# A change to a kernel

A Trainium2 kernel in raw Bass. Each change is traced through the code before it is run; then its result is given, and at the end why.

## The inputs

From the reference program:

~~~python
kernel_name = 'mk_flamingo_gated_d1_seqx_r2_8a8de3'
~~~

The reference program's inputs, by name, type and shape:

~~~text
x: float32 [8, 224, 2048]
ctx_1024: float32 [8, 750, 512]
mask_SxS2_ff0: float32 [224, 750]
g_xattn: float32 [1]
g_ffn: float32 [1]
L0_ffn_Wq: float32 [64, 2048]
L0_ffn_Wr: float32 [48, 64]
L0_ffn_aux_keys: float32 [512, 64]
L0_ffn_aux_values: float32 [512, 2048]
L0_ffn_Wvd: float32 [128, 2048]
L0_ffn_Wvu: float32 [2048, 128]
L0_ffn_Wu1: float32 [512, 2048]
L0_ffn_bu1: float32 [512]
L0_ffn_Wu2: float32 [1, 512]
L0_ffn_bu2: float32 [1]
L0_ffn_gate_w1: float32 []
L0_ffn_gate_bias: float32 []
L0_ffn_log_rel: float32 [512]
~~~

## The kernel

This version passes the check below. Parts that the changes do not touch are left out, as marked.

~~~python
from contextlib import ExitStack
import concourse.bass as bass
from concourse import mybir
ALU = mybir.AluOpType
ACT = mybir.ActivationFunctionType
AX = mybir.AxisListType
F32 = mybir.dt.float32
BF16 = mybir.dt.bfloat16
BATCH, SEQ, HID = 8, 224, 2048
CTX, CDIM = 750, 512
HEADS, KV = 32, 8
REP = HEADS // KV
D = HID // HEADS
GW = REP * D
TOP = 128
REST = SEQ - TOP
QUAD = TOP // REP
NB = REST // QUAD
NCH = 6
CW = 768
LAST = CTX - 5 * 128
MAIN = 512
MID = CTX - MAIN
GROUPS = BATCH * KV
PAIRS = GROUPS // 2
UNITS = REP + NB
NU = GROUPS * UNITS
EPS = 1e-5
BOT, RDIM, NSLOT, TOPK, VB, F1 = 64, 48, 512, 8, 128, HID // 4
KC = HID // 128
ROWS = BATCH * SEQ
TILES = ROWS // 128
B_TILES = TILES - BATCH
TAU_LOW, TAU_HIGH, EARLY_EXIT = 0.5, 2.0, 0.05
STAGE_SLOTS = 3
LATE_STATS = {1: (4, 5), 2: (6, 7), 3: (8, 9), 4: (10, 11), 5: (12, 13)}
EARLY = 3
EARLY_AT = GROUPS - 1 - 4 * EARLY
LOG_STEP = 6
Z_HALVED = 5
WVU_PIECES = range(4, 8)
FINISH = {8: (0, 1), 9: (2, 3), 10: (4, 5), 11: (6, 7), 12: (8, 9), 13: (10,), 14: (11, 12, 13)}
GATES = (range(0, 7), range(7, 9), range(9, 10), range(10, 11), range(11, 12), range(12, 13))
ONE_EXP_CAP = 80.0
EULER = 2.718281828459045
RING = 3
QUARTERED = 4
def high(ap):
    return ap.bitcast(BF16)[..., 1::2]
def chunk_rows(c):
    return LAST if c == NCH - 1 else 128
def evac_on_dve(n):
    return False
def evacs_before(n, on_dve):
    whole, part = divmod(n, UNITS)
    return sum(whole + (1 if m < part else 0) for m in range(UNITS) if evac_on_dve(m) == on_dve)
def flamingo_block(nc, x_top, x_rest, k_t, v_rows, mask, g_x, av_t, wvd_t, w1_t, wq_t, wr, wr_rows_in, keys_t, log_rel, rel, b1, w2, wvu_t,
                   scalars, spill, out):
    with ExitStack() as ctx:
        def sb(name, shape, dt=F32):
            return ctx.enter_context(nc.sbuf_tensor(name, shape, dt))
        def pb(name, shape):
            return ctx.enter_context(nc.psum_tensor(name, shape, F32))
        def sem(name):
            return ctx.enter_context(nc.semaphore(name))
        ident = sb("ident", [128, 128])
        ones = sb("ones", [128, 128])
        tanh_gx = sb("tanh_gx", [128, 1])
# ... lines 69 to 71 left out
        mv_rest = sb("mv_rest", [QUAD, NB, 2])
        quad = sb("quad", [128, 128])
        own_mv = sb("own_mv", [128, NB, 2])
        own_dev = sb("own_dev", [128, NB])
        own_sq = sb("own_sq", [128, NB])
        own_sum = sb("own_sum", [128, NB])
        ln_mv = sb("ln_mv", [128, 1 + NB, 2])
        ln_ve = sb("ln_ve", [128, 1 + NB])
        ln_half = sb("ln_half", [128, 1 + NB])
# ... lines 81 to 113 left out
        KEEP = BATCH * HID + KC * F1 + KC * F1 // 2 + 2 * KC * BOT + 2 * NSLOT
        SHARED = 23368
        arena = sb("arena", [128, KEEP + SHARED])
        used = {"keep": 0, "attention": KEEP, "ffn": KEEP}
        def carve(phase, shape, dt=F32):
# ... lines 119 to 131 left out
            elif len(shape) == 5:
                ap = ap.rearrange("p (a b c d) -> p a b c d", a=shape[1], b=shape[2], c=shape[3])
            return ap
        xa = carve("keep", [128, BATCH, HID])
        w1_raw = carve("keep", [128, KC, F1])
# ... lines 137 to 144 left out
        wvu_lo = arena[:, wq_at:wq_at + HID // 2].bitcast(BF16)
        mask_sb = carve("attention", [128, 1 + NB, CTX])
        s_sb = carve("attention", [128, RING, CW])
        p_sb = carve("attention", [128, RING, CW])
        p_lo = carve("attention", [128, RING, CW], BF16)
        xn_top = carve("attention", [128, 2, 2 * GW])
        xn_rest = carve("attention", [128, NB, KV * D])
        k_raw = carve("attention", [128, 2, CTX])
        k_lo = carve("attention", [128, 2, CTX], BF16)
        v_raw = carve("attention", [128, 2, NCH, D])
        v_hi = carve("attention", [128, 2, NCH, D + 1], BF16)
        v_lo = carve("attention", [128, 2, NCH, D], BF16)
        q_t = carve("attention", [128, 2, 2, UNITS, 128], BF16)
        xb = carve("attention", [128, 3, NB, KV * D])
# ... lines 159 to 165 left out
        wvd_stage = slots[:, :, 2 * NSLOT:2 * NSLOT + 2 * VB].rearrange("p s (k n) -> p s k n", k=2)
        v2_lo = keys_raw[:, 0:2 * VB].bitcast(BF16).rearrange("p (m n) -> p m n", m=4)
        w_lo = keys_raw[:, 2 * VB:4 * VB].bitcast(BF16).rearrange("p (m n) -> p m n", m=4)
        v2 = carve("ffn", [128, 4, VB])
        b1_rows = carve("ffn", [128, F1])
        w2_rows = carve("ffn", [128, F1])
        w_rows = carve("ffn", [128, NSLOT])
        w_t = carve("ffn", [128, 4, 128])
        z_cat = carve("ffn", [128, TILES, 2, 128], BF16)
        v2_hi = carve("ffn", [128, 4, VB], BF16)
        carve("ffn", [128, 8])
        q_aug = carve("ffn", [128, 128])
        q_cat = carve("ffn", [128, 128], BF16)
        rel_rows = carve("ffn", [128, NSLOT])
        q_tmp = carve("ffn", [128, BOT])
        q_rows = carve("ffn", [128, BOT])
        g_rows = carve("ffn", [128, F1])
        wvu = carve("ffn", [128, HID])
        psum = pb("psum", [128, 8, 512])
        flat_ps = psum[:, :, :].rearrange("p b n -> p (b n)")
        mix_ps = psum[:, 6:8, :]
        def score_at(n):
            return 0 if n % 2 == 0 else 2 * 512 - MID
        def score_cols(n, main):
            if n % 2 == 0:
                return slice(0, MAIN) if main else slice(MAIN, CTX)
            return slice(MID, CTX) if main else slice(0, MID)
        def turned_at(n):
            return 3 * 512 + n % 2 * CW
        def main_chunks(n):
            return range(0, 4) if n % 2 == 0 else range(2, NCH)
        def mid_chunks(n):
            return range(4, NCH) if n % 2 == 0 else range(0, 2)
        consts_set = sem("consts_set")
        ident_ready = sem("ident_ready")
        pads_zero = sem("pads_zero")
        v_ones_set = sem("v_ones_set")
        gx_loaded = sem("gx_loaded")
        gx_tanh = sem("gx_tanh")
        mask_loaded = sem("mask_loaded")
        mask_rest_loaded = sem("mask_rest_loaded")
        quad_set = sem("quad_set")
        own_merged = sem("own_merged")
        own_averaged = sem("own_averaged")
        own_step = sem("own_step")
        own_spread = sem("own_spread")
        rest_joined = sem("rest_joined")
        rest_widened = sem("rest_widened")
        top_loaded = [sem(f"top_loaded{b}") for b in range(BATCH)]
        rest_loaded = [sem(f"rest_loaded{i}") for i in range(3)]
        top_summed = sem("top_summed")
        rest_summed = sem("rest_summed")
        rest_gathered = sem("rest_gathered")
        rest_merged = sem("rest_merged")
# ... lines 220 to 238 left out
        scored = sem("scored")
        maxed = sem("maxed")
        exped = sem("exped")
        turned = sem("turned")
        evac_a = sem("evac_a")
        evac_v = sem("evac_v")
        p_split = sem("p_split")
        valued = sem("valued")
# ... lines 247 to 319 left out
        def place(k):
            window, m = divmod(k, UNITS)
            return window, m
        def turned_slot(n):
            u, m = n // UNITS % 2, n % UNITS
            if m < REP:
                return m % 2, (0 if u == 0 else 5) + m // 2
            return u, 2 + (m - REP)
        def turn_range(window):
            return range(0, 4) if window % 2 == 0 else range(4, 7)
        FIRST_TURNS = (range(0, 2), range(2, 5), range(5, 7))
        FIRST_BANK = (1, 0, 1)
        def queries_before(pair):
            return 4 * pair + 2 if pair else 0
        def evac_wait(eng, n):
            if evac_on_dve(n):
                eng.wait_ge(evac_v, evacs_before(n + 1, True))
            else:
                eng.wait_ge(evac_a, evacs_before(n + 1, False))
        def rows_of(t):
            return xa[:, t, :] if t < BATCH else x2b[:, t - BATCH, :]
        def finish_part(t, i):
            tiles = FINISH.get(t, ())
            if len(tiles) == 1:
                return (tiles[0], i // 2) if i % 2 == 0 else None
            return (tiles[i // 4], i % 4) if tiles else None
        ORDER = [u for t in sorted(FINISH) for u in FINISH[t]]
        def parts_before(u, n):
            return 4 * ORDER.index(u) + n
        TAIL = FINISH[TILES]
        TAIL_SEQ = (7, 0, 1, 3, 4, 5, 2, 7, 0, 1, 3, 4)
        TAIL_BANKS = {(u, n): TAIL_SEQ[4 * i + n] for i, u in enumerate(TAIL) for n in range(4)}
        def tail_user(u, n):
            at = 4 * TAIL.index(u) + n
            users = [k for k in range(at) if TAIL_SEQ[k] == TAIL_SEQ[at]]
            return users[-1] if users else None
        def aux_ps(u, n):
            return psum[:, TAIL_BANKS.get((u, n), 7), :]
        FIRST = -2 * UNITS
        TO_CLOSE = 2
        @block.sync
        def _(sp):
            def load_rest(b):
                sp.dma_start(xb[:, b % 3], x_rest[b]).then_inc(rest_loaded[b % 3], 16)
            def load_top(b):
                sp.dma_start(xa[:, b, :], x_top[b]).then_inc(top_loaded[b], 16)
            def load_k(g):
                for part in range(2):
                    sp.dma_start(k_raw[D * part:D * part + D, g % 2, :], k_t[g]).then_inc(k_loaded[g % 2], 16)
            def load_v(g):
                sp.dma_start(v_raw[:, g % 2], v_rows[g].rearrange("p (c d) -> p c d", c=NCH)).then_inc(v_loaded[g % 2], 16)
            def gather_rest(b):
                sp.wait_ge(rest_summed, b + 1)
                for r in range(REP):
                    sp.dma_start(gathered[:, :, r, :], stats_rest[QUAD * r:QUAD * r + QUAD]).then_inc(rest_gathered, 16)
            def spread_rest(b):
                sp.wait_ge(rest_merged, b)
                for r in range(REP):
                    sp.dma_start(ln_mv[QUAD * r:QUAD * r + QUAD, 1:1 + NB, :], mv_rest[:]).then_inc(rest_spread, 16)
            def spill_rest(b):
                sp.wait_ge(x_added, KV * (b + 1))
                for r in range(REP):
                    for j in range(NB):
                        at = b * REST + j * QUAD
                        sp.dma_start(spill[at:at + QUAD].rearrange("i (g r d) -> i g r d", g=KV, r=REP)[:, :, r, :],
                                     xb[QUAD * r:QUAD * r + QUAD, b % 3, j].rearrange("i (g d) -> i g d", g=KV)).then_inc(spilled[b % 3], 16)
# ... lines 386 to 421 left out
            def load_piece(i):
                slot = i % STAGE_SLOTS
                sp.dma_start(av_stage[:, slot], av_t[i]).then_inc(v2_loaded[slot], 16)
                sp.dma_start(wvd_stage[:, slot], wvd_t[i]).then_inc(v2_loaded[slot], 16)
# ... lines 426 to 452 left out
        def _(pool):
            pool.memset(ident[:, :], 0.0).then_inc(consts_set, 1)
            pool.wait_ge(consts_set, 1)
            pool.affine_select(out=ident[:, :], in_=ident[:, :], compare_op=ALU.not_equal, fill=1.0,
# ... lines 457 to 464 left out
            pool.wait_ge(consts_set, 2)
            pool.memset(quad[:, :], 0.0).then_inc(quad_set, 1)
            for q in range(REP):
                pool.wait_ge(quad_set, q + 1)
# ... lines 469 to 471 left out
            def root(i, cols):
                if i == 0:
                    pool.wait_ge(top_merged, 1)
                elif i == 1:
                    pool.wait_ge(rest_joined, 1)
                else:
                    pool.wait_ge(rest_spread, 16 * REP * (i - 1))
                    pool.wait_ge(top_merged, i)
                pool.tensor_scalar(ln_ve[:, cols], ln_mv[:, cols, 1], EPS, float(D), ALU.add, ALU.mult).then_inc(ln_ve_done, 1)
            def factors(i, cols):
                pool.wait_ge(ln_ve_done, i + 1)
# ... lines 483 to 490 left out
                pool.wait_ge(ln_scale_done, 2 * i + 1)
                pool.tensor_tensor(ln_neg[:, cols], ln_mv[:, cols, 0], ln_scale[:, cols], ALU.mult).then_inc(ln_scale_done, 1)
                pool.wait_ge(ln_scale_done, 2 * i + 2)
                pool.tensor_tensor(ln_bias[:, cols], ln_neg[:, cols], ln_minus[:, cols], ALU.mult).then_inc(ln_done, 1)
            def split_k(g):
                pool.wait_ge(k_loaded[g % 2], 32 * (g // 2 + 1))
                if g >= 2:
                    pool.wait_ge(scored, UNITS * (g - 1))
                pool.tensor_tensor(k_lo[:, g % 2, :], k_raw[:, g % 2, :], high(k_raw[:, g % 2, :]),
                                   ALU.subtract).then_inc(k_split, 1)
            steps = [0]
            def small(ins):
                steps[0] += 1
                ins.then_inc(small_step, 1)
                pool.wait_ge(small_step, steps[0])
            def root2(first, last):
                cols = slice(first, last)
                pool.wait_ge(mv2_done, last)
                small(pool.tensor_tensor(ga[:, cols], mv_all[:, cols, 1], eps_col[:, cols], ALU.add))
                pool.tensor_tensor(rstd_all[:, cols], ga[:, cols], half_col[:, cols], ALU.pow).then_inc(rstd2_done, last - first)
            whole = slice(0, 1 + NB)
            top_col, rest_cols = slice(0, 1), slice(1, 1 + NB)
# ... lines 513 to 522 left out
            for k in range(FIRST, NU):
                window, m = place(k)
                n = k + 2
                if 0 <= n < NU:
                    evac_wait(pool, n)
                    pool.tensor_tensor(p_lo[:, n % RING, :], p_sb[:, n % RING, :], high(p_sb[:, n % RING, :]),
                                       ALU.subtract).then_inc(p_split, 1)
# ... lines 530 to 560 left out
            def split_w(t):
                pool.wait_ge(w_t_ready, t + 1)
                if t > Z_HALVED:
                    pool.wait_ge(z_summed, t)
                pool.tensor_tensor(w_lo, w_t, high(w_t), ALU.subtract).then_inc(w_split, 1)
# ... lines 566 to 594 left out
            def sigmoid(cols):
                small(pool.tensor_scalar(gb[:, cols], ga[:, cols], ONE_EXP_CAP, None, ALU.min))
                small(pool.tensor_tensor(ga[:, cols], euler[:, cols], gb[:, cols], ALU.pow))
                small(pool.tensor_scalar(gb[:, cols], ga[:, cols], 1.0, None, ALU.add))
                small(pool.tensor_tensor(ga[:, cols], gb[:, cols], minus_one[:, cols], ALU.pow))
# ... lines 600 to 621 left out
            def column(i):
                return last_col[:, i:i + 1]
            pool.wait_ge(weighed, TILES)
            small(pool.tensor_tensor(ga[:, u:u + 1], wsum_all[:, u:u + 1], one, ALU.pow))
# ... lines 626 to 639 left out
        def _(act):
# ... lines 641 to 643 left out
            def norm_top(pair):
                b, at = pair // 4, pair % 4 * 2 * GW
                act.wait_ge(ln_done, b + 2 if b else 1)
                act.activation(xn_top[:, pair % 2, :], xa[:, b, at:at + 2 * GW], ACT.Identity, bias=ln_bias[:, 0:1],
                               scale=ln_scale[:, 0:1]).then_inc(top_normed, 1)
            def norm_rest(b, j):
                act.wait_ge(ln_done, b + 2)
                act.activation(xn_rest[:, j, :], xb[:, b % 3, j, :], ACT.Identity, bias=ln_bias[:, 1 + j:2 + j],
                               scale=ln_scale[:, 1 + j:2 + j]).then_inc(rest_normed, 1)
            def round_h(t, j):
                act.wait_ge(h_turned, 4 * t + j + 1)
                if t >= 1:
                    act.wait_ge(w1_quarter, 4 * (t - 1) + j + 1)
                act.activation(h_hi[:, j], psum[:, j % 2, :].rearrange("p (k n) -> p k n", k=4), ACT.Copy).then_inc(h_hi_done, 1)
            def round_q(bank, pair, half, turns, count):
                act.wait_ge(q_turned, count)
                act.activation(q_t[D * half:D * half + D, pair % 2, half, turns[0]:turns[-1] + 1, :],
                               mix_ps[D * half:D * half + D, bank, 0:128 * len(turns)].rearrange("p (t n) -> p t n", n=128),
                               ACT.Copy).then_inc(q_hi_done, 1)
            def round_first(i):
                for half in range(2):
                    round_q(FIRST_BANK[i], 0, half, FIRST_TURNS[i], i + 1)
            norm_top(0)
            round_first(0)
            for k in range(FIRST, NU):
                window, m = place(k)
                n = k + 2
                if 0 <= n < NU and not evac_on_dve(n):
                    act.wait_ge(turned, n + 1)
                    act.activation(p_sb[:, n % RING, :], flat_ps[:, turned_at(n):turned_at(n) + CW], ACT.Copy).then_inc(evac_a, 1)
                n = k + 4
                if 0 <= n < NU:
                    act.wait_ge(maxed, n + 1)
                    act.activation(s_sb[:, n % RING, 0:CTX], s_sb[:, n % RING, 0:CTX], ACT.Exp, bias=neg_max[:, n % 4, :],
                                   scale=-1.0).then_inc(exped, 1)
                g = window + 1
                if m == 0 and 0 <= g < GROUPS:
                    act.wait_ge(v_loaded[g % 2], 16 * (g // 2 + 1))
                    if g >= 2:
                        act.wait_ge(valued, UNITS * (g - 1))
                    else:
                        act.wait_ge(v_ones_set, 1)
                    act.activation(v_hi[:, g % 2, :, 0:D], v_raw[:, g % 2], ACT.Copy).then_inc(v_hi_done, 1)
                pair = window // 2 + 1
                if m == 4 and 1 <= pair < PAIRS:
                    act.wait_ge(q_turned, window + 4)
                if k in (-3, -2):
                    round_first(k + 4)
                later = (window - 3) // KV + 1
                if m == 6 and window >= 1:
                    if window % KV in (1, 2):
# ... lines 695 to 701 left out
                if window == 2 and m == 2:
                    act.wait_ge(small_loaded, 80)
                    act.activation(tanh_gf[:, :], scal[:, 0:1], ACT.Tanh).then_inc(gf_tanh, 1)
                    act.activation(keys_hi[:, :], keys_raw, ACT.Copy, scale=float(BOT) ** -0.5).then_inc(keys_hi_done, 1)
                if window == 3 and m == 2:
                    act.wait_ge(weights_loaded, 16)
                    act.activation(wq_cat[:, :, 0:BOT], wq_raw, ACT.Copy).then_inc(wq_hi_done, 1)
                if k in (NU - 4, NU - 3):
                    round_h(0, k - (NU - 4))
            def base(u):
                act.wait_ge(base_ready, 1)
                act.activation(rows_of(u), rows_of(u), ACT.Identity, bias=base_bias[:, u:u + 1],
                               scale=base_scale[:, u:u + 1]).then_inc(base_done, 1)
            def query_lo(t):
                act.wait_ge(query_quarter, 4 * t + 4)
                if t >= 1:
                    act.wait_ge(q_joined, t)
                act.activation(q_tmp, psum[:, 3, BOT:2 * BOT], ACT.Copy).then_inc(q_half, 1)
            def store_quarter(u, n):
                act.wait_ge(y_added, parts_before(u, n + 1))
                act.dma_start(out[u, :, 512 * n:512 * n + 512], rows_of(u)[:, 512 * n:512 * n + 512]).then_inc(out_stored, 16)
            def query_hi(t):
                act.wait_ge(q_ready, t + 1)
                if t >= 1:
                    act.wait_ge(routed, t)
                act.activation(q_cat[0:BOT, :], q_aug[0:BOT, :], ACT.Copy).then_inc(q_cat_hi, 1)
            def gelu(t):
                act.wait_ge(preact_done, t + 1)
                act.activation(g_rows, g_rows, ACT.Gelu_apprx_tanh).then_inc(gelu_done, 1)
            def weigh(t):
                act.wait_ge(selected, t + 1)
                act.activation(w_rows, w_rows, ACT.Exp, bias=neg_top[:, :], scale=-1.0, accum_out=wsum_all[:, t:t + 1]).then_inc(weighed, 1)
            def copy_w(t):
                act.wait_ge(w_turned, t + 1)
                act.activation(w_t, psum[:, 6, :].rearrange("p (m n) -> p m n", m=4), ACT.Copy).then_inc(w_t_ready, 1)
            def round_z(t):
                act.wait_ge(z_summed, t + 1)
                act.activation(z_cat[:, t, 0, :], psum[:, 6, 0:128], ACT.Copy).then_inc(z_ready, 1)
            round_h(0, 2)
            round_h(0, 3)
            act.wait_ge(rk_summed, 1)
            act.wait_ge(spilled[(BATCH - 3) % 3], 16 * REP * NB * ((BATCH - 3) // 3 + 1))
            act.activation(g_rows[0:RDIM, :], psum[0:RDIM, 5, :], ACT.Copy, scale=float(RDIM) ** -0.5).then_inc(rk_ready, 1)
            round_h(1, 0)
            act.wait_ge(route_summed, 1)
            act.activation(rk_aug[0:BOT, :], psum[0:BOT, 4, :], ACT.Copy).then_inc(tables_ready, 1)
            round_h(1, 1)
            round_h(1, 2)
            query_lo(0)
            query_hi(0)
            for t in range(1, TILES):
                if t + 1 <= TILES:
                    round_h(t, 3)
                if t == 1:
                    act.wait_ge(v2_piece, KC // 2)
                    act.activation(v2, psum[:, 6, :].rearrange("p (m n) -> p m n", m=4), ACT.Copy).then_inc(v2_ready, 1)
                if t == 1:
                    weigh(0)
# ... lines 760 to 793 left out
        def _(pe):
            pe.wait_ge(ident_ready, 1)
            def turn_first(i):
                pe.wait_ge(top_normed, 1)
                if i == 1:
                    pe.wait_ge(rest_first, NB)
                if i == 2:
                    pe.wait_ge(q_split, 2)
                turn_rows(0, FIRST_TURNS[i], FIRST_BANK[i])
            def turn_q(window):
                pair = window // 2 + 1
                if pair == 1:
                    pe.wait_ge(top_second, 1)
                else:
                    pe.wait_ge(top_normed, pair)
                if pair >= 4:
                    pe.wait_ge(rest_normed, NB * (pair // 4 - 1) + (2 if pair % 4 == 0 and window % 2 == 0 else NB))
                if window == 0:
                    pe.wait_ge(rest_widened, NB)
                    pe.wait_ge(q_split, 6)
                if window >= 1:
                    pe.wait_ge(x_added, window)
                turn_rows(pair, turn_range(window), (window + 1) % 2)
            def turn_rows(pair, turns, bank):
                at = pair % 4 * 2 * D
                for i, turn in enumerate(turns):
                    if turn < 2:
                        src = xn_top[:, pair % 2, turn * 128:turn * 128 + 128]
                    elif turn < 2 + NB:
                        src = xn_rest[:, turn - 2, at:at + 2 * D]
                    else:
                        src = xn_top[:, pair % 2, GW + (turn - 5) * 128:GW + (turn - 5) * 128 + 128]
                    mm = pe.transpose(mix_ps[:, bank, i * 128:(i + 1) * 128], src, ident[:, :])
                mm.then_inc(q_turned, 1)
            def score_main(n):
                g, m = n // UNITS, n % UNITS
                pair = g // 2
                half, turn = turned_slot(n)
                if m == 0:
                    pe.wait_ge(k_split, g + 1)
                if g % 2 == 0 and m in (0, 1):
                    pe.wait_ge(q_split, queries_before(pair) + m + 1)
                if pair == 0 and (g, m) == (0, REP):
                    pe.wait_ge(q_split, 3)
                if pair == 0 and g == 1 and m in (0, 1):
                    pe.wait_ge(q_split, 5 + m)
                if pair > 0 and (g % 2, m) in ((0, UNITS - 1), (1, 1)):
                    pe.wait_ge(q_split, queries_before(pair) + 3 + half)
                if n >= 2:
                    pe.wait_ge(maxed, n - 1)
                for i in range(2):
                    cols = score_cols(n, True)
                    kk = high(k_raw[:, g % 2, cols]) if i == 0 else k_lo[:, g % 2, cols]
                    pe.matmul(flat_ps[:, score_at(n) + cols.start:score_at(n) + cols.stop], q_t[:, pair % 2, half, turn, :], kk,
                              start=(i == 0), stop=(i == 1))
            def score_mid(n):
                g = n // UNITS
                half, turn = turned_slot(n)
                if n >= 1:
                    pe.wait_ge(maxed, n)
                for i in range(2):
                    cols = score_cols(n, False)
                    kk = high(k_raw[:, g % 2, cols]) if i == 0 else k_lo[:, g % 2, cols]
                    mm = pe.matmul(flat_ps[:, score_at(n) + cols.start:score_at(n) + cols.stop], q_t[:, g // 2 % 2, half, turn, :], kk,
                                   start=(i == 0), stop=(i == 1))
                mm.then_inc(scored, 1)
            def turn_main(n):
                pe.wait_ge(exped, n + 1)
                if n == 0:
                    pe.wait_ge(pads_zero, 1)
                if n >= 2:
                    evac_wait(pe, n - 2)
                for c in main_chunks(n):
                    at = turned_at(n) + c * 128
                    pe.transpose(flat_ps[:, at:at + 128], s_sb[:, n % RING, c * 128:(c + 1) * 128], ident[:, :])
            def turn_mid(n):
                if n >= 1:
                    evac_wait(pe, n - 1)
                for c in mid_chunks(n):
                    at = turned_at(n) + c * 128
                    mm = pe.transpose(flat_ps[:, at:at + 128], s_sb[:, n % RING, c * 128:(c + 1) * 128], ident[:, :])
                mm.then_inc(turned, 1)
            def value(n):
                g, m = n // UNITS, n % UNITS
                u = g % 2
                if m == 0:
                    pe.wait_ge(v_split, g + 1)
                    if g >= 2:
                        pe.wait_ge(x_added, g - 1)
                    pe.wait_ge(q_split, min(2 * g + 6, 4 * PAIRS + 2) if g else 4)
                evac_wait(pe, n)
                at = m * (D + 1)
                o = mix_ps[:, g % 2, at:at + D + 1]
                for c in range(NCH):
                    rows = chunk_rows(c)
                    hi = high(p_sb[0:rows, n % RING, c * 128:(c + 1) * 128])
                    pe.matmul(o, hi, v_hi[0:rows, u, c, :], start=(c == 0), stop=False, skip_group_check=True)
                    pe.matmul(o[:, 0:D], hi, v_lo[0:rows, u, c, :], start=False, stop=False, skip_group_check=True)
                pe.wait_ge(p_split, n + 1)
                for c in range(NCH):
                    rows = chunk_rows(c)
                    lo = p_lo[0:rows, n % RING, c * 128:(c + 1) * 128]
                    mm = pe.matmul(o, lo, v_hi[0:rows, u, c, :], start=False, stop=(c == NCH - 1), skip_group_check=True)
                mm.then_inc(valued, 1)
            def turn_h(t, j):
                pe.wait_ge(h_staged, 4 * t + j + 1)
                if t == 0 and j == 0:
                    pe.wait_ge(maxed, NU)
                if t >= 1 or j >= 2:
                    pe.wait_ge(h_split, 4 * t + j - 1)
                for k in range(4):
                    mm = pe.transpose(psum[:, j % 2, k * 128:(k + 1) * 128], h_rows[:, j % 2, k * 128:(k + 1) * 128], ident[:, :])
                mm.then_inc(h_turned, 1)
            def sum_wide(t, j, halves=range(2)):
                if 0 in halves:
# ... lines 909 to 913 left out
                for kk in range(2 * halves[0], 2 * halves[-1] + 2):
                    k = 4 * j + kk
                    for n, (h, w) in enumerate(((h_hi, high(w1_raw[:, k, :])), (h_hi, w1_lo[:, k, :]), (h_lo, high(w1_raw[:, k, :])))):
                        mm = pe.matmul(psum[:, 2, :], h[:, j, kk, :], w, start=(k == 0 and n == 0), stop=(k == KC - 1 and n == 2))
                if 1 in halves:
                    mm.then_inc(w1_quarter, 1)
            def sum_query(t, j):
                pe.wait_ge(h_split, 4 * t + j + 1)
                if t == 0 and j == 0:
                    pe.wait_ge(wq_split, 2)
                    pe.wait_ge(evac_a, evacs_before(NU, False))
                if j == 0 and t >= 1:
                    pe.wait_ge(q_ready, t)
                for kk in range(4):
                    k = 4 * j + kk
                    pe.matmul(psum[:, 3, 0:2 * BOT], h_hi[:, j, kk, :], wq_cat[:, k, :], start=(k == 0), stop=False, skip_group_check=True)
                    mm = pe.matmul(psum[:, 3, 0:BOT], h_lo[:, j, kk, :], wq_cat[:, k, 0:BOT], start=False, stop=(k == KC - 1),
                                   skip_group_check=True)
                mm.then_inc(query_quarter, 1)
            turn_first(0)
            pe.wait_ge(quad_set, 1 + REP)
            pe.wait_ge(own_merged, 1)
            pe.matmul(psum[:, 5, 0:NB], quad[:, :], own_mv[:, :, 0], start=True, stop=True).then_inc(own_averaged, 1)
            for k in range(FIRST, NU):
                window, m = place(k)
                if 0 <= k + 2 < NU:
                    turn_main(k + 2)
                    turn_mid(k + 2)
                if 0 <= k + 5 < NU:
                    score_main(k + 5)
                if k >= 0:
                    value(k)
                if k in (NU - 4, NU - 3):
                    turn_h(0, k - (NU - 4))
                if k == NU - 2:
                    sum_wide(0, 0)
                if 0 <= k + 5 < NU:
                    score_mid(k + 5)
                if k + 5 == 0:
                    pe.wait_ge(own_step, 3)
                    pe.matmul(psum[:, 3, 0:NB], quad[:, :], own_sum[:, :], start=True, stop=True).then_inc(own_spread, 1)
                if m == 2 and 1 <= window // 2 + 1 < PAIRS:
                    turn_q(window)
                if k in (-3, -2):
                    turn_first(k + 4)
            def sum_v2(pieces):
                for i in pieces:
                    pe.wait_ge(v2_loaded[i % STAGE_SLOTS], 32 * (1 + i // STAGE_SLOTS))
                    for kk in range(2):
                        for m in range(4):
                            mm = pe.matmul(psum[:, 6, m * 128:(m + 1) * 128], av_stage[:, i % STAGE_SLOTS, kk, m * 128:(m + 1) * 128],
                                           wvd_stage[:, i % STAGE_SLOTS, kk, :], start=(i == 0 and kk == 0 and m == 0),
                                           stop=(i == KC // 2 - 1 and kk == 1), skip_group_check=True)
                    mm.then_inc(v2_piece, 1)
            def aux_part(t, i):
                part = finish_part(t, i)
                if part is None:
                    return
                u, n = part
                if ORDER.index(u) == 0 and n == 0:
                    pe.wait_ge(wvu_split, len(WVU_PIECES))
                    pe.wait_ge(mean_scaled, 1)
# ... lines 976 to 989 left out
                elif bank == 2:
                    pe.wait_ge(preact_done, TILES)
                cols = slice(512 * n, 512 * n + 512)
                for first, (z, w) in enumerate(((0, high(wvu[:, cols])), (0, wvu_lo[:, cols]), (1, high(wvu[:, cols])))):
                    mm = pe.matmul(aux_ps(u, n), z_cat[:, u, z, :], w, start=(first == 0), stop=(first == 2))
                mm.then_inc(aux_summed, 1)
            def turn_w(t):
                pe.wait_ge(weighed, t + 1)
                if t == 0:
                    pe.wait_ge(v2_ready, 1)
                if t >= 1:
                    pe.wait_ge(z_split, t)
                for m in range(4):
                    mm = pe.transpose(psum[:, 6, m * 128:(m + 1) * 128], w_rows[:, m * 128:(m + 1) * 128], ident[:, :])
                mm.then_inc(w_turned, 1)
            def sum_z(t):
                if t < Z_HALVED:
# ... lines 1007 to 1009 left out
                else:
# ... lines 1011 to 1013 left out
                    for m in range(4):
                        for n, (v, w) in enumerate(((v2_hi[:, m, :], high(w_t[:, m, :])), (v2_hi[:, m, :], w_lo[:, m, :]),
                                                    (v2_lo[:, m, :], high(w_t[:, m, :])))):
                            mm = pe.matmul(psum[:, 6, 0:128], v, w, start=(m == 0 and n == 0), stop=(m == 3 and n == 2))
                mm.then_inc(z_summed, 1)
            def turn_query(t):
                pe.wait_ge(q_joined, t + 1)
                pe.transpose(psum[0:BOT, 3, 128:256], q_rows, ident[:, :]).then_inc(query_turned, 1)
            def route(t):
                pe.wait_ge(q_ready, t + 1)
# ... lines 1024 to 1032 left out
                pe.matmul(psum[:, 5, :], q_cat, keys_hi[:, :], start=True, stop=False)
                pe.matmul(psum[:, 5, :], q_cat, keys_lo[:, :], start=False, stop=True).then_inc(routed, 1)
            turn_h(0, 2)
            turn_h(0, 3)
            sum_query(0, 0)
            pe.wait_ge(small_loaded, 80)
            pe.matmul(psum[0:RDIM, 5, :], wr_t[:, :], keys_raw[0:BOT, :], start=True, stop=True).then_inc(rk_summed, 1)
            sum_wide(0, 1)
            sum_query(0, 1)
            turn_h(1, 0)
            pe.wait_ge(rk_ready, 1)
            pe.matmul(psum[0:BOT, 4, :], wr_rows[:, :], g_rows[0:RDIM, :], start=True, stop=True).then_inc(route_summed, 1)
            pe.wait_ge(x_added, GROUPS)
            sum_v2(range(0, 2))
# ... lines 1047 to 1058 left out
            for t in range(1, TILES):
# ... lines 1060 to 1085 left out
                if t == LOG_STEP:
                    pe.wait_ge(log_summed, 1)
                    pe.matmul(psum[:, 7, 0:1], ones[:, :], log_sum[:, 0:1], start=True, stop=True).then_inc(mean_summed, 1)
                sum_wide(t, 3, range(0, 1))
                aux_part(t, 6)
# ... lines 1091 to 1101 left out
        def _(dve):
            dve.memset(s_sb[:, :, CTX:CW], 0.0).then_inc(pads_zero, 1)
            dve.memset(v_hi[:, :, :, :], 1.0).then_inc(v_ones_set, 1)
            dve.memset(rk_aug[:, :], 0.0).then_inc(pads_set, 1)
            def top_stats(b, c):
                if c == 0:
                    dve.wait_ge(top_loaded[b], 16)
                ins = dve.bn_stats(stats_top[:, c, :], xa[:, b, 512 * c:512 * c + 512])
                if c == 3:
                    ins.then_inc(top_summed, 1)
            def rest_stats(b, j):
                if j == 0:
                    dve.wait_ge(rest_loaded[b % 3], 16 * (b // 3 + 1))
                ins = dve.bn_stats(stats_rest[:, j, :], xb[:, b % 3, j, :])
                if j == NB - 1:
                    ins.then_inc(rest_summed, 1)
            def merge_top(b):
                dve.wait_ge(top_summed, b + 1)
                dve.bn_aggr(ln_mv[:, 0, :], stats_top[:, :, :]).then_inc(top_merged, 1)
            def merge_rest(b):
                dve.wait_ge(rest_gathered, 16 * REP * b)
                for j in range(NB):
                    ins = dve.bn_aggr(mv_rest[:, j, :], gathered[:, j, :, :])
                ins.then_inc(rest_merged, 1)
            def split_q(bank, pair, half, turns, count):
                if pair == 0:
                    dve.wait_ge(q_hi_done, count)
                else:
                    dve.wait_ge(q_hi_own, count - 6)
                dve.tensor_tensor(q_t[D - D * half:2 * D - D * half, pair % 2, half, turns[0]:turns[-1] + 1, :],
                                  mix_ps[D * half:D * half + D, bank, 0:128 * len(turns)].rearrange("p (t n) -> p t n", n=128),
                                  q_t[D * half:D * half + D, pair % 2, half, turns[0]:turns[-1] + 1, :],
                                  ALU.subtract).then_inc(q_split, 1)
            def split_first(i):
                for half in range(2):
                    split_q(FIRST_BANK[i], 0, half, FIRST_TURNS[i], 2 * i + half + 1)
            for c in range(4):
                top_stats(0, c)
            merge_top(0)
            for j in range(NB):
                rest_stats(0, j)
            dve.wait_ge(rest_summed, 1)
            for j in range(NB):
                ins = dve.bn_aggr(own_mv[:, j, :], stats_rest[:, j, :])
            ins.then_inc(own_merged, 1)
            split_first(0)
            dve.wait_ge(own_averaged, 1)
            dve.tensor_tensor(own_dev[:, :], own_mv[:, :, 0], psum[:, 5, 0:NB], ALU.subtract).then_inc(own_step, 1)
            dve.wait_ge(own_step, 1)
            dve.tensor_tensor(own_sq[:, :], own_dev[:, :], own_dev[:, :], ALU.mult).then_inc(own_step, 1)
            dve.wait_ge(own_step, 2)
            dve.tensor_tensor(own_sum[:, :], own_sq[:, :], own_mv[:, :, 1], ALU.add).then_inc(own_step, 1)
            dve.tensor_copy(ln_mv[:, 1:1 + NB, 0], psum[:, 5, 0:NB])
            dve.wait_ge(own_spread, 1)
            dve.tensor_copy(ln_mv[:, 1:1 + NB, 1], psum[:, 3, 0:NB]).then_inc(rest_joined, 1)
            dve.wait_ge(mask_loaded, 16)
            dve.wait_ge(gx_tanh, 1)
            def add_part(g, units):
                b, slot = g // KV, g % KV
                o = mix_ps[:, g % 2, 0:UNITS * (D + 1)].rearrange("p (m e) -> p m e", m=UNITS)
                if units[0] == 0:
                    dve.wait_ge(valued, UNITS * (g + 1))
                    inverse = mix_ps[:, g % 2, 512 - UNITS:512]
                    dve.reciprocal(inverse, o[:, :, D]).then_inc(den_done, 1)
                    dve.wait_ge(den_done, 2 * g + 1)
                    dve.tensor_scalar(r_den[:, :], inverse, tanh_gx[:, 0:1], None, ALU.mult).then_inc(den_done, 1)
                    dve.wait_ge(den_done, 2 * g + 2)
                for m in units:
                    if m < REP:
                        xs = xa[:, b, slot * GW + m * D:slot * GW + m * D + D]
                    else:
                        xs = xb[:, b % 3, m - REP, slot * D:slot * D + D]
                    ins = dve.scalar_tensor_tensor(xs, o[:, m, 0:D], r_den[:, m:m + 1], xs, ALU.mult, ALU.add)
                if units[-1] == UNITS - 1:
                    ins.then_inc(x_added, 1)
            def stats_of(t):
                if t >= BATCH:
                    dve.wait_ge(x2_loaded[t - BATCH], 16)
                if t >= 1:
                    dve.wait_ge(mv2_done, t)
                for c in range(4):
                    bank_stats(t, c)
                merge2(t)
            def bank_stats(t, c):
                ins = dve.bn_stats(bn2[:, c, :], rows_of(t)[:, 512 * c:512 * c + 512])
                if c == 3:
                    ins.then_inc(bn2_done, 1)
            def merge2(t):
                dve.wait_ge(bn2_done, t + 1)
                dve.bn_aggr(mv_all[:, t, :], bn2[:, :, :]).then_inc(mv2_done, 1)
            def stage_h(t, j):
                rows = rows_of(t)
                if j == 0:
                    dve.wait_ge(rstd2_done, t + 1)
                if t >= 1 or j >= 2:
                    dve.wait_ge(h_turned, 4 * t + j - 1)
                dve.tensor_scalar(h_rows[:, j % 2, :], rows[:, 512 * j:512 * j + 512], mv_all[:, t, 0:1], rstd_all[:, t:t + 1],
                                  ALU.subtract, ALU.mult).then_inc(h_staged, 1)
            def next_stats(window, m):
                if (window, m) in ((0, 2), (0, 5), (1, 2), (1, 5)):
                    for j in {(0, 2): (0, 1), (0, 5): (2,)}.get((window, m), ()):
                        rest_stats(1, j)
                    for c in {(1, 2): (0, 1), (1, 5): (2, 3)}.get((window, m), ()):
                        top_stats(1, c)
                b, at = divmod(window + 5, KV)
                b += 1
                if m == 2 and window >= 3 and b < BATCH and at < NB:
                    rest_stats(b, at)
                elif m == 2 and window >= 3 and b < BATCH and at < NB + 4:
                    top_stats(b, at - NB)
            def split_h(t, j):
                dve.wait_ge(h_hi_done, 4 * t + j + 1)
                dve.tensor_tensor(h_lo[:, j], psum[:, j % 2, :].rearrange("p (k n) -> p k n", k=4), h_hi[:, j],
                                  ALU.subtract).then_inc(h_split, 1)
            for k in range(FIRST, NU + TO_CLOSE):
                window, m = place(k)
                n = k + 4
                if n == REP:
                    dve.wait_ge(mask_rest_loaded, 16)
                if 0 <= n < NU:
                    dve.wait_ge(scored, n + 1)
                    dve.tensor_tensor_reduce(s_sb[:, n % RING, 0:CTX], flat_ps[:, score_at(n):score_at(n) + CTX],
                                             mask_sb[:, max(n % UNITS - REP + 1, 0), :],
                                             -1.0, 3.4e38, ALU.add, ALU.min, neg_max[:, n % 4, :]).then_inc(maxed, 1)
                n = k + 2
                if 0 <= n < NU and evac_on_dve(n):
                    dve.wait_ge(turned, n + 1)
                    dve.tensor_copy(p_sb[:, n % RING, :], flat_ps[:, turned_at(n):turned_at(n) + CW]).then_inc(evac_v, 1)
                if m == 0 and window >= 1:
                    add_part(window - 1, range(0, 3))
                if m == 1 and window >= 1:
                    add_part(window - 1, range(3, UNITS))
                pair = window // 2 + 1
                if m == 3 and 1 <= pair < PAIRS:
                    turns = turn_range(window)
                    dve.wait_ge(q_turned, window + 4)
                    for half in range(2):
                        dve.tensor_copy(q_t[D * half:D * half + D, pair % 2, half, turns[0]:turns[-1] + 1, :],
                                        mix_ps[D * half:D * half + D, (window + 1) % 2, 0:128 * len(turns)].rearrange("p (t n) -> p t n", n=128)
                                        ).then_inc(q_hi_own, 1)
                if m in (4, 5) and 1 <= pair < PAIRS:
                    split_q((window + 1) % 2, pair, m - 4, turn_range(window), 2 * (window + 3) + m - 4 + 1)
                if k in (-2, -1):
                    split_first(k + 3)
                next_stats(window, m)
                b = window // KV + 1
                if 0 <= window < GROUPS and b < BATCH:
                    if window % KV == 2 and m == 2:
                        merge_top(b)
# ... lines 1251 to 1272 left out
            def dot(t):
                dve.wait_ge(gelu_done, t + 1)
                dve.tensor_tensor_reduce(g_rows, g_rows, w2_rows, 1.0, 0.0, ALU.mult, ALU.add, learned[:, t:t + 1]).then_inc(dotted, 1)
# ... lines 1276 to 1293 left out
            def preact(t):
                if t == 0:
                    dve.wait_ge(rows_loaded, 32)
                dve.wait_ge(w1_quarter, 4 * t + 4)
                if t >= 1:
                    dve.wait_ge(dotted, t)
                dve.tensor_tensor(g_rows, psum[:, 2, :], b1_rows, ALU.add).then_inc(preact_done, 1)
            def join_query(t):
                dve.wait_ge(q_half, t + 1)
                if t >= 1:
                    dve.wait_ge(query_turned, t)
                dve.tensor_tensor(q_rows, psum[:, 3, 0:BOT], q_tmp, ALU.add).then_inc(q_joined, 1)
            def place_query(t):
                dve.wait_ge(query_turned, t + 1)
                if t >= 1:
                    dve.wait_ge(routed, t)
                dve.tensor_copy(q_aug[0:BOT, :], psum[0:BOT, 3, 128:256]).then_inc(q_ready, 1)
            def split_query(t):
                dve.wait_ge(q_cat_hi, t + 1)
                dve.tensor_tensor(q_cat[BOT:128, :], q_aug[0:BOT, :], q_cat[0:BOT, :], ALU.subtract).then_inc(q_cat_done, 1)
            def finish(t, i):
                part = finish_part(t, i)
                if part is None:
                    return
                u, n = part
                if n == 0:
                    dve.wait_ge(base_done, ORDER.index(u) + 1)
                    if u < TILES - 1:
                        dve.wait_ge(gate_ready, u + 1)
                dve.wait_ge(aux_summed, parts_before(u, n) + 1)
                rows = rows_of(u)[:, 512 * n:512 * n + 512]
                dve.scalar_tensor_tensor(rows, aux_ps(u, n), aux_scale[:, u:u + 1], rows, ALU.mult, ALU.add).then_inc(y_added, 1)
            def split_z(t):
                dve.wait_ge(z_ready, t + 1)
                dve.tensor_tensor(z_cat[:, t, 1, :], psum[:, 6, 0:128], z_cat[:, t, 0, :], ALU.subtract).then_inc(z_split, 1)
            def late_stats(t, i):
                if t not in LATE_STATS:
                    return
                u, c = LATE_STATS[t][i // 4], i % 4
                if c == 0:
                    if u >= BATCH:
                        dve.wait_ge(x2_loaded[u - BATCH], 16)
                    dve.wait_ge(mv2_done, u)
                bank_stats(u, c)
                if c == 3:
                    merge2(u)
# ... lines 1340 to 1411 left out
_OUT = (BATCH, SEQ, HID)
def kernel(**inputs):
# ... lines 1414 to 1447 left out
    for name, v in laid.items():
        v = _np.ascontiguousarray(v)
        arrays[f"in_{name}"] = v
        args.append(nc.dram_tensor(f"in_{name}", v.shape, _mybir.dt.from_np(v.dtype), kind="ExternalInput").ap())
    spill = nc.dram_tensor("spill", (BATCH * REST, HID), F32, kind="Internal").ap()
    o = nc.dram_tensor("out_0", (TILES, 128, HID), F32, kind="ExternalOutput").ap()
# ... lines 1454 to 1460 left out
~~~

## The check

Each version is built for the chip and then run in the instruction-level simulator with its race detector on. The run must end, and the outputs must be finite and agree with the reference within bounds. A version can fail by a data race, a semaphore race, a deadlock, NaN or inf, wrong values, a read of memory that it has not written, or a refusal by the build. The simulator fills memory that was never written with NaN and refuses most reads of bytes that still belong to an earlier tile.

## Change 1, to the kernel above

~~~diff
--- before.py
+++ after.py
@@ -857,21 +857,29 @@
                     mm = pe.matmul(flat_ps[:, score_at(n) + cols.start:score_at(n) + cols.stop], q_t[:, g // 2 % 2, half, turn, :], kk,
                                    start=(i == 0), stop=(i == 1))
                 mm.then_inc(scored, 1)
+            def turn_half(n, c, half):
+                rows = slice(64 * half, 64 * half + 64)
+                at = turned_at(n) + c * 128 + 64 * half
+                return pe.transpose(flat_ps[:, at:at + 64], s_sb[rows, n % RING, c * 128:(c + 1) * 128], ident[rows, rows])
+            def main_halves(n):
+                return [(c, half) for c in tuple(main_chunks(n))[2:] for half in range(2)]
+            def mixed_halves(n):
+                own, shared = tuple(main_chunks(n))[:2], tuple(mid_chunks(n))
+                first = [pair for i in range(2) for pair in ((own[i], 0), (shared[i], 1))]
+                return first + [pair for i in range(2) for pair in ((shared[i], 0), (own[i], 1))]
             def turn_main(n):
                 pe.wait_ge(exped, n + 1)
                 if n == 0:
                     pe.wait_ge(pads_zero, 1)
                 if n >= 2:
                     evac_wait(pe, n - 2)
-                for c in main_chunks(n):
-                    at = turned_at(n) + c * 128
-                    pe.transpose(flat_ps[:, at:at + 128], s_sb[:, n % RING, c * 128:(c + 1) * 128], ident[:, :])
+                for c, half in main_halves(n):
+                    turn_half(n, c, half)
             def turn_mid(n):
                 if n >= 1:
                     evac_wait(pe, n - 1)
-                for c in mid_chunks(n):
-                    at = turned_at(n) + c * 128
-                    mm = pe.transpose(flat_ps[:, at:at + 128], s_sb[:, n % RING, c * 128:(c + 1) * 128], ident[:, :])
+                for c, half in mixed_halves(n):
+                    mm = turn_half(n, c, half)
                 mm.then_inc(turned, 1)
             def value(n):
                 g, m = n // UNITS, n % UNITS
~~~

### Trace

1. The diff, one hunk, in order.
- `turn_half(n, c, half)`: a transpose of 64 partitions, `s_sb[rows, n % RING, c*128:(c+1)*128]`, with `ident[rows, rows]`, into 64 columns of `flat_ps` at `turned_at(n) + c*128 + 64*half`.
- `main_halves(n)`: the last two chunks of `main_chunks(n)`, half 0 then half 1 of each.
- `mixed_halves(n)`: the first two main chunks interleaved with the two mid chunks.
- `turn_main` and `turn_mid` loop over these lists. Their waits on `exped`, `pads_zero` and `evac_a`, and the increment of `turned`, are unchanged. PSUM banks 3, 4 and 5 are touched.

2. Shapes and values. The input is [64, 128] on partitions 64·half onward. Its transpose is [128, 64], and the output `flat_ps[:, at:at + 64]` is 128 partitions by 64 fp32 columns. `ident[64:128, 64:128]` is the diagonal block of the 128×128 identity, so it is a 64×64 identity that starts on partition 64, as the data does. Column j of the old 128-wide output held query row j; half 1 puts rows 64..127 at columns 64..127 of the same chunk. The layout that `act.activation(p_sb[:, n % RING, :], ...)` copies out is the old one. The Trainium skill, "TensorE: Matmul & The Clock Gate", states that the row tile position follows the start partition of both operands, at 0, 32, 64 or 96. Half 0 is therefore row tile 0 and half 1 is row tile 64: legal positions, and different tiles. The source is SBUF and the target is PSUM in fp32, inside one bank.

3. Coverage and banks. `turned_at(n)` is 1536 for even n and 2304 for odd n; a bank is 512 columns.
- Even n: chunks 0..3 start at 1536, 1664, 1792, 1920 (bank 3); chunks 4, 5 at 2048, 2176 (bank 4).
- Odd n: chunks 0, 1 start at 2304, 2432 (bank 4); chunks 2..5 at 2560, 2688, 2816, 2944 (bank 5).

For even n, `main_halves` is (2,0), (2,1), (3,0), (3,1), all bank 3. `mixed_halves` has own = (0,1), shared = (4,5): (0,0) bank 3, (4,1) bank 4, (1,0) bank 3, (5,1) bank 4, (4,0) bank 4, (0,1) bank 3, (5,0) bank 4, (1,1) bank 3. For odd n, main is (4,0), (4,1), (5,0), (5,1) in bank 5; own = (2,3) in bank 5, shared = (0,1) in bank 4. Twelve distinct halves in each case fill all 768 columns, so the evacuation reads no column left unwritten. n = 0, 1, a middle n such as 200, and the last, NU − 1 = 64·7 − 1 = 447 (odd), all fall in these two patterns.

4. Are reads of `s_sb` still covered? `turn_main` waits `exped >= n + 1`, and `pads_zero >= 1` at n = 0 for columns 750..767, which chunk 5 reads. `turn_mid(k + 2)` comes directly after `turn_main(k + 2)` on the PE queue, behind those waits. The bytes are written by `tensor_tensor_reduce`, the `Exp` activation and `dve.memset(s_sb[:, :, CTX:CW], 0.0)`, for all 128 partitions. Both halves find written data.

5. Are writes against ScalarE's reads still covered? The copy of unit n − 2 read the same 768 columns; `evac_wait(pe, n - 2)` precedes every transpose of unit n. Bank 4 is shared with unit n − 1: at n = 1 the copy of unit 0 reads 1536..2303, banks 3 and 4. `turn_main(1)` writes only bank 5, and every bank-4 write sits in `turn_mid` after `evac_wait(pe, n - 1)`, which is `evac_a >= 1` at n = 1 and `evac_a >= 447` at n = 447. Moving chunks from main to mid only places them behind a later wait. ScalarE and TensorE stay apart.

6. Semaphore counts. `turned` gets one increment per unit, on the last transpose, (1,1) or (3,1). The tensor-engine page cited in step 2 states that matmuls start and end in program order even across row tiles, so one increment on the last is a sound signal for all twelve. `act.wait_ge(turned, n + 1)` sees the same values as before; no wait was removed or added, so no cycle arises.

7. Neighbours on the PE queue: do two row tiles write one bank with nothing between them? The Trainium skill, "PSUM — Partial Sum Buffer", states that different row tiles must not access one bank at the same time, that software has to synchronise them, and that two TensorE writes from different row tiles of one tiling mode into one bank × quadrant raise the collision error at four or more fp32 columns per matmul. Matmuls on distinct row groups also run concurrently, starting a few nanoseconds apart, so program order of start and end does not remove the overlap.

At n = 0 (k = −2), `turn_main` issues (2,0): rows 0..63, columns 1792..1855, bank 3, partitions 0..127. The next instruction is (2,1): rows 64..127, columns 1856..1919, bank 3, partitions 0..127. The loop is `for c, half in main_halves(n): turn_half(n, c, half)`, and `turn_half` carries neither a wait nor a `then_inc`. The two write 64 columns each into all four quadrants of bank 3. Disjoint columns do not help, since the unit of collision is bank × quadrant. (2,1)→(3,0) and (3,0)→(3,1) repeat it. No line orders these pairs.

8. Does the interleave in `mixed_halves` avoid it there? Its first four alternate row tile 0 in bank 3 with row tile 64 in bank 4. At the seam, (5,1) is row tile 64 into bank 4 and the next, (4,0), is row tile 0 into bank 4, with no wait. Also (1,0) into bank 3 is followed three instructions later by (0,1) into bank 3 with no semaphore. For n ≥ 1 `evac_wait(pe, n - 1)` lies between (3,1) and (0,0), but it waits on ScalarE's copy and says nothing of the completion of (3,1). Odd n show the same in banks 5 and 4. The hazard recurs in each of the 448 units.

9. Other users of these banks. The prologue matmul into `psum[:, 3, 0:NB]` is read by VectorE before `rest_joined`; the ScalarE part that follows from it up to `rest_first` is left out, and the first bank-3 transpose stays at the same queue position in `turn_main(0)`. No SBUF or PSUM space is added.

10. Weighing. Shapes, values, coverage, cross-engine waits and counts close in steps 2 to 6. The open fault is the unordered pair of TensorE writes from row tiles 0 and 64 into bank 3, present in the instruction stream on every schedule and first met at n = 0. A refusal of the 64-row transpose by the build is possible, but the tile positions are legal and no printed line points to it. The forecast is a failure by a PSUM bank conflict between (2,0) and (2,1) in `turn_main(0)`.

Verdict before the run: it fails with a data race (chance of passing: 14 in 100).

### Result

The version failed with a data race.

~~~text
PsumBankConflict: PSUM bank conflict (core 0): PE WRITE(psum) and the earlier PE WRITE(psum) both use PSUM bank 3, partitions 0-31, and nothing orders them: the earlier instruction is PE instruction #20 and engine PE is only synchronized with PE instructions through #12. PSUM collision: two Tensor Engine matmuls from different row tiles (stationary operands at SBUF partitions 0 and 64, tiling mode 64x128) write the same PSUM bank quadrant (partitions 0-127 and 0-127) without ordering. The PE array runs different row tiles of one tiling mode concurrently; on trn2 this is NRT error 1004 (PSUM_COLLISION) at 4 or more fp32 columns per matmul and silently wrong sums at 1-2 columns.
Prior Instruction I-5019 :  PE Matmult wait:S[pads_zero]>=1 out=[dt.float32@psum_set+1792:[[4096, 128], [1, 64]]] in=[dt.float32@ident_set:[[128, 64], [1, 64]], dt.float32@arena_set+35000:[[55112, 64], [1, 128]]] start_tensor_calc=True stop_tensor_calc=True is_transpose=True tile_size=(64, 128) tile_position=(0, 0) 
Current Instruction I-5020 :  PE Matmult out=[dt.float32@psum_set+1856:[[4096, 128], [1, 64]]] in=[dt.float32@ident_set+8256:[[128, 64], [1, 64]], dt.float32@arena_set+3562168:[[55112, 64], [1, 128]]] start_tensor_calc=True stop_tensor_calc=True is_transpose=True tile_size=(64, 128) tile_position=(64, 0) 
~~~

## Trying a fix

Step 7 found it: I-5019 is (2,0) at column 1792, I-5020 is (2,1) at 1856, row tiles 0 and 64 in bank 3, with PE synchronized only through #12. Each switch of row tile in a bank, including step 8's seam, needs a completion wait.

~~~diff
--- before.py
+++ after.py
@@ -241,4 +241,5 @@
         exped = sem("exped")
         turned = sem("turned")
+        halves_turned = sem("halves_turned")
         evac_a = sem("evac_a")
         evac_v = sem("evac_v")
@@ -863,9 +864,18 @@
                 return pe.transpose(flat_ps[:, at:at + 64], s_sb[rows, n % RING, c * 128:(c + 1) * 128], ident[rows, rows])
             def main_halves(n):
-                return [(c, half) for c in tuple(main_chunks(n))[2:] for half in range(2)]
+                return [(c, half) for half in range(2) for c in tuple(main_chunks(n))[2:]]
             def mixed_halves(n):
                 own, shared = tuple(main_chunks(n))[:2], tuple(mid_chunks(n))
-                first = [pair for i in range(2) for pair in ((own[i], 0), (shared[i], 1))]
-                return first + [pair for i in range(2) for pair in ((shared[i], 0), (own[i], 1))]
+                first = [pair for i in range(2) for pair in ((own[i], 1), (shared[i], 0))]
+                return first + [pair for i in range(2) for pair in ((shared[i], 1), (own[i], 0))]
+            def turn_halves(n, halves, count):
+                switch = len(halves) // 2
+                for i, (c, half) in enumerate(halves):
+                    if i == switch:
+                        pe.wait_ge(halves_turned, count)
+                    mm = turn_half(n, c, half)
+                    if i == switch - 1:
+                        mm.then_inc(halves_turned, 1)
+                return mm
             def turn_main(n):
                 pe.wait_ge(exped, n + 1)
@@ -874,11 +884,9 @@
                 if n >= 2:
                     evac_wait(pe, n - 2)
-                for c, half in main_halves(n):
-                    turn_half(n, c, half)
+                turn_halves(n, main_halves(n), 2 * n + 1)
             def turn_mid(n):
                 if n >= 1:
                     evac_wait(pe, n - 1)
-                for c, half in mixed_halves(n):
-                    mm = turn_half(n, c, half)
+                mm = turn_halves(n, mixed_halves(n), 2 * n + 2)
                 mm.then_inc(turned, 1)
             def value(n):
~~~

Each bank switches row tile only behind a wait: main goes 0 to 64, mid starts with own 64 and shared 0, then swaps both after its wait. Between units evac_wait orders the banks. Counts 2n+1 and 2n+2 end at 896, each incremented before its wait, so no cycle arises. All twelve halves remain. The risks are one more semaphore and a detector that does not take one increment as covering both row tiles. Chance of passing: 86 in 100.

The patched version passed the check.

The run confirms that the patched order and its counts pass the race detector; the patched version was not run on a chip. The patch cures the fault: each of the two waits stands at a real switch of row tile. It gives up overlap of tiles 0 and 64 in `main_halves`, which had none without a race, and keeps the interleave in `mixed_halves`. No run tested the wait in `turn_mid` alone.

## Why change 1 failed

The rule that decides is in the message and in the Trainium skill, "PSUM — Partial Sum Buffer": different row tiles of one tiling mode must not write one bank × quadrant without synchronisation. Before the change these transposes read `s_sb` on all 128 partitions, one tile position, so queue order was enough. A chip would be harmed: the page and the message give error 1004 at four or more columns.

The trace in hindsight. Step 7 decided it and named the pair in the message. Step 6 also holds: the patched version relies on one increment after earlier transposes, as `turned` does. The result settles the doubt of step 10: the build accepted the 64-row transposes, as `tile_size=(64, 128)` shows. The second fault, in step 8, (5,1) followed by (4,0) in bank 4, never showed in a run, since the check stopped earlier; the patched version puts a wait at that seam. Step 9 rested on left-out lines up to `rest_first` and said so, but it gave them to ScalarE without support: the printed wait on `rest_joined` is Pool's, in `root`, and no printed ScalarE line increments `rest_first`.

To carry over. When a transpose or matmul is split over row tiles, list the PSUM bank and the quadrants that each part writes: where parts from different row tiles of one tiling mode share a bank × quadrant, the later one needs a wait on the completion of the earlier one or an explicit drain, even where their columns are disjoint.
